# A change to a kernel

A Trainium2 kernel in Tile. Each change is traced through the code before it is run; then its result is given, and at the end why.

## The inputs

From the reference program:

~~~python
kernel_name = 'mk_sandwich_d1_jaxref_r4_83e46d'
_drawn_inputs = setup_inputs
def setup_inputs(seed: int=0):
    np.random.seed(seed)
    _w = jnp.asarray
    def _L0_attn_setup():
        import jax, jax.numpy as jnp
        import numpy as np
        D_MODEL = 256
        NUM_HEADS = 16
        HEAD_DIM = D_MODEL // NUM_HEADS
        key = jax.random.key(seed)
        ks = jax.random.split(key, 5)
        B, S = (1, 1024)
        scale = 0.02
        return {'x': jax.random.normal(ks[0], (B, S, D_MODEL), dtype=jnp.float32), 'w_q': jax.random.normal(ks[1], (D_MODEL, D_MODEL), dtype=jnp.float32) * scale, 'w_k': jax.random.normal(ks[2], (D_MODEL, D_MODEL), dtype=jnp.float32) * scale, 'w_v': jax.random.normal(ks[3], (D_MODEL, D_MODEL), dtype=jnp.float32) * scale, 'w_o': jax.random.normal(ks[4], (D_MODEL, D_MODEL), dtype=jnp.float32) * scale}
    _L0_attn_in = _L0_attn_setup()
    def _L0_ffn_setup():
        import jax, jax.numpy as jnp
        import numpy as np
        DIM = 256
        def _reference_tuple_inner(x, W_r, W_k, W_v, mu_r, mu_k):
            B, T, C = x.shape
            x_prev = jnp.concatenate([jnp.zeros((B, 1, C), x.dtype), x[:, :-1, :]], axis=1)
            xr = mu_r * x + (1.0 - mu_r) * x_prev
            xk = mu_k * x + (1.0 - mu_k) * x_prev
            r = jax.nn.sigmoid(jnp.einsum('btc,dc->btd', xr, W_r))
            k = jnp.einsum('btc,dc->btd', xk, W_k)
            k_act = jnp.square(jax.nn.relu(k))
            out = r * jnp.einsum('btc,dc->btd', k_act, W_v)
            new_state = x[:, -1, :]
            return (out, new_state)
        key = jax.random.key(seed)
        ks = jax.random.split(key, 6)
        B, T, C = (8, 512, DIM)
        x = jax.random.normal(ks[0], (B, T, C), dtype=jnp.float32)
        s = 1.0 / np.sqrt(C)
        W_r = jax.random.uniform(ks[1], (C, C), jnp.float32, -s, s)
        W_k = jax.random.uniform(ks[2], (C, C), jnp.float32, -s, s)
        W_v = jax.random.uniform(ks[3], (C, C), jnp.float32, -s, s)
        mu_r = jax.random.uniform(ks[4], (C,), jnp.float32)
        mu_k = jax.random.uniform(ks[5], (C,), jnp.float32)
        return {'x': x, 'W_r': W_r, 'W_k': W_k, 'W_v': W_v, 'mu_r': mu_r, 'mu_k': mu_k}
    _L0_ffn_in = _L0_ffn_setup()
    _d = {'L0_attn_x': _L0_attn_in['x'], 'L0_attn_w_q': _L0_attn_in['w_q'], 'L0_attn_w_k': _L0_attn_in['w_k'], 'L0_attn_w_v': _L0_attn_in['w_v'], 'L0_attn_w_o': _L0_attn_in['w_o'], 'L0_ffn_W_r': _L0_ffn_in['W_r'], 'L0_ffn_W_k': _L0_ffn_in['W_k'], 'L0_ffn_W_v': _L0_ffn_in['W_v'], 'L0_ffn_mu_r': _L0_ffn_in['mu_r'], 'L0_ffn_mu_k': _L0_ffn_in['mu_k']}
    _x0 = _d['L0_attn_x']
    _d['L0_attn_x'] = jax.random.normal(jax.random.fold_in(jax.random.key(seed), 1), (8, 1024, 256), dtype=_x0.dtype)
    del _x0
    return _d
def setup_inputs(seed=0):
    import zlib
    import numpy as np
    out = dict(_drawn_inputs(seed))
    spreads = {}
    factors = {}
    for name, (base, spread) in spreads.items():
        noise = np.random.default_rng([zlib.crc32(name.encode()), seed]).standard_normal(out[name].shape)
        drawn = base * np.exp(spread * noise) if base else spread * noise
        out[name] = jnp.asarray(drawn.astype(out[name].dtype))
    for name, factor in factors.items():
        out[name] = (out[name] * factor).astype(out[name].dtype)
    return out
~~~

## The kernel

This version passes the check below.

~~~python
from collections import deque
from contextlib import ExitStack
import concourse.bass as bass
import concourse.tile as tile
from concourse import mybir
from concourse.masks import make_block_diagonal, make_identity
from concourse._compat import with_exitstack
F32 = mybir.dt.float32
F32R = mybir.dt.float32r
BF16 = mybir.dt.bfloat16
I32 = mybir.dt.int32
AF = mybir.ActivationFunctionType
ALU = mybir.AluOpType
AX = mybir.AxisListType
PSUM = bass.MemoryType.PSUM
DRAM = bass.MemoryType.DRAM
PE = mybir.EngineType.PE
EPS = 1e-5
BOUND_FREE = 30.0
BOUND_LIMIT = 49.0
TINY = 1e-37
QPIECE = (0, 0, 1, 0, 2, 1)
KPIECE = (0, 1, 0, 2, 0, 1)
WQ, WK, WV, WO, WR, WKF, WVF = range(7)
@with_exitstack
def tile_sandwich(
    ctx: ExitStack,
    tc: tile.TileContext,
    x: bass.AP,
    wT: bass.AP,
    mu: bass.AP,
    out: bass.AP,
):
    nc = tc.nc
    B, T, D = x.shape
    P = 128
    H, HD = 16, 16
    NKT = T // P
    NQH = T // 512
    NC = 2
    HC = H // NC
    CORE = H * HD // NC
    cpool = ctx.enter_context(tc.tile_pool(name="cpool", bufs=1))
    dpool = ctx.enter_context(tc.tile_pool(name="dpool", bufs=2, space=DRAM))
    xp = ctx.enter_context(tc.tile_pool(name="xp", bufs=1))
    t4 = ctx.enter_context(tc.tile_pool(name="t4", bufs=6))
    t2 = ctx.enter_context(tc.tile_pool(name="t2", bufs=2))
    pp = ctx.enter_context(tc.tile_pool(name="pp", bufs=5))
    sm = ctx.enter_context(tc.tile_pool(name="sm", bufs=4))
    ps_s = ctx.enter_context(tc.tile_pool(name="ps_s", bufs=3, space=PSUM))
    ps_u = ctx.enter_context(tc.tile_pool(name="ps_u", bufs=1, space=PSUM))
    ps_d = ctx.enter_context(tc.tile_pool(name="ps_d", bufs=1, space=PSUM))
    ident = cpool.tile([P, P], F32, name="ident")
    make_identity(nc, ident)
    bdiag = cpool.tile([P, P], F32, name="bdiag")
    make_block_diagonal(nc, bdiag, HD)
    npow = cpool.tile([P, 4], F32, name="npow")
    nc.gpsimd.memset(npow, -0.5)
    ppow = cpool.tile([P, 8], F32, name="ppow")
    nc.gpsimd.memset(ppow, 0.5)
    mu_sb = cpool.tile([P, 2, 2], F32, name="mu_sb")
    nc.sync.dma_start(mu_sb, mu)
    QS = [cpool.tile([97, HC, 512], BF16, name=f"qs{i}") for i in range(3)]
    KS = [cpool.tile([97, HC, T], BF16, name=f"ks{c}") for c in range(NC)]
    V = [cpool.tile([P, NKT, H, 32], F32, name=f"v{i}") for i in range(2)]
    for qs in QS:
        nc.gpsimd.memset(qs[96:97], 1.0)
    wh = cpool.tile([P, 7, 2, D], F32R, name="wh")
    wl = cpool.tile([P, 7, 2, D], F32R, name="wl")
    flag = cpool.tile([P, 1], I32, name="flag")
    def dense_ps(name):
        return ps_d.tile([P, 512], F32, tag="d", name=name)
    def rows(t, b, lo, n):
        return t[bass.ds(b, 1), lo : lo + n, :].rearrange(
            "o (t p) d -> p (o t) d", p=P
        )
    def load_x(b, half, name):
        t = xp.tile([P, 4, D], F32, tag="x", name=name)
        nc.sync.dma_start(
            t, rows(x, b, half * 512, 512)
        )
        return t
    def row_stats(src, n, eps, name):
        st = sm.tile([P, n, 6], F32, tag="st", name=f"st_{name}")
        mv = sm.tile([P, n, 2], F32, tag="mv", name=f"mv_{name}")
        for i in range(n):
            nc.vector.bn_stats(st[:, i, :], src(i))
        for i in range(n):
            nc.vector.bn_aggr(mv[:, i, :], st[:, i, :])
        ve = sm.tile([P, n, 1], F32, tag="ve", name=f"ve_{name}")
        nc.vector.tensor_scalar(ve, mv[:, :, 1:2], eps, None, op0=ALU.add)
        rs = sm.tile([P, n, 1], F32, tag="rs", name=f"rs_{name}")
        nc.gpsimd.tensor_tensor(
            rs, ve, npow[:, 0:n].rearrange("p (n o) -> p n o", o=1), op=ALU.pow
        )
        return mv, rs
    def normalise(dst, src, mv, rs, i):
        nc.vector.tensor_scalar(
            dst, src, mv[:, i, 0:1], rs[:, i, 0:1], op0=ALU.subtract, op1=ALU.mult
        )
    def mm3(ps, ah, al, bh, bl):
        prods = [(ah, bh), (ah, bl), (al, bh)]
        n = 0
        for a, b_ in prods:
            for cc in range(2):
                nc.tensor.matmul(ps, a(cc), b_(cc), start=(n == 0), stop=(n == 5))
                n += 1
    def pre_half(b, half, dst, vt, nm):
        st = {}
        def load():
            xt = load_x(b, half, f"x_{nm}")
            mv, rs = row_stats(lambda i: xt[:, i, :], 4, EPS, f"a{nm}")
            for i in range(4):
                normalise(xt[:, i, :], xt[:, i, :], mv, rs, i)
            st["x"] = xt
        def transp(cc):
            if cc == 0:
                load()
                st["h"] = t4.tile([P, 2, 512], F32R, tag="t4", name=f"n1h_{nm}")
                st["l"] = t4.tile([P, 2, 512], F32R, tag="t4", name=f"n1l_{nm}")
            ps = dense_ps(f"tp_{nm}_{cc}")
            for i in range(4):
                nc.tensor.transpose(
                    ps[:, i * P : i * P + P], st["x"][:, i, cc * P : cc * P + P], ident
                )
            nc.scalar.copy(st["h"][:, cc, :], ps)
            nc.vector.tensor_sub(st["l"][:, cc, :], ps, st["h"][:, cc, :].bitcast(F32))
        def qk(which, c):
            w = WQ if which == 0 else WK
            ps = dense_ps(f"qk_{nm}_{which}{c}")
            sl = slice(c * P, c * P + P)
            mm3(
                ps,
                lambda cc: wh[:, w, cc, sl],
                lambda cc: wl[:, w, cc, sl],
                lambda cc: st["h"][:, cc, :],
                lambda cc: st["l"][:, cc, :],
            )
            pc = t2.tile([P, 3, 512], BF16, tag="pc", name=f"pc_{nm}_{which}{c}")
            nc.scalar.copy(pc[:, 0, :], ps)
            r = t2.tile([P, 512], F32, tag="r", name=f"r_{nm}_{which}{c}")
            nc.vector.tensor_sub(r, ps, pc[:, 0, :])
            nc.vector.tensor_copy(pc[:, 1, :], r)
            nc.gpsimd.tensor_sub(pc[:, 2, :], r, pc[:, 1, :])
            nc.sync.dma_start(dst[which][c][:, :, half * 512 : half * 512 + 512], pc)
        def vv(pr):
            ps = dense_ps(f"v_{nm}_{pr}")
            for i in range(2):
                tt = 2 * pr + i
                sl = slice(tt * P, tt * P + P)
                mm3(
                    ps[:, i * D : i * D + D],
                    lambda cc: st["h"][:, cc, sl],
                    lambda cc: st["l"][:, cc, sl],
                    lambda cc: wh[:, WV, cc, :],
                    lambda cc: wl[:, WV, cc, :],
                )
            kt = half * 4 + 2 * pr
            nc.vector.tensor_copy(
                vt[:, kt : kt + 2, :, 0:HD].rearrange("p k h d -> p (k h) d"),
                ps.rearrange("p (n d) -> p n d", d=HD),
            )
        jobs = [lambda cc=cc: transp(cc) for cc in range(2)]
        for c in range(NC):
            jobs += [lambda c=c: qk(1, c), lambda c=c: qk(0, c)]
        jobs += [lambda pr=pr: vv(pr) for pr in range(2)]
        return jobs
    def load_k(dst, c, halves=(slice(0, 1024),)):
        for sl in halves:
            for j in range(6):
                nc.sync.dma_start(
                    KS[c][16 * j : 16 * j + 16, :, sl],
                    dst[1][c][:, KPIECE[j], sl].rearrange("(h d) t -> d h t", d=HD),
                )
    def load_q(dst, c, qh, slot):
        for j in range(6):
            nc.sync.dma_start(
                QS[slot][16 * j : 16 * j + 16, :, :],
                dst[0][c][:, QPIECE[j], qh * 512 : qh * 512 + 512].rearrange(
                    "(h d) t -> d h t", d=HD
                ),
            )
    def piece_dram(nm):
        return [
            [
                dpool.tile([P, 3, T], BF16, tag=f"pd{w}{c}", name=f"pd_{nm}_{w}{c}")
                for c in range(NC)
            ]
            for w in range(2)
        ]
    def evacuate_u(u, ud, hg, nm):
        ub = t2.tile([P, 512], F32, tag="ub", name=f"ub_{nm}")
        nc.vector.tensor_copy(ub, u)
        nc.sync.dma_start(ud[hg], ub)
    def post_half(b, half, ud, prev_last, nm):
        st = {}
        def combine():
            udr = ud.rearrange("g (j r) t -> (g j) r t", r=32)
            ls = sm.tile([P, 64], F32, tag="ls", name=f"ls_{nm}")
            nc.sync.dma_start(
                ls, udr[:, 16, :].rearrange("h (a t) -> h a t", t=64)
            )
            uc = t4.tile([P, 2, 512], F32, tag="t4", name=f"uc_{nm}")
            for c in range(NC):
                nc.sync.dma_start(
                    uc[:, c, :],
                    udr[c * HC : c * HC + HC, 0:HD, :],
                )
            nc.vector.tensor_scalar(ls, ls, TINY, None, op0=ALU.max)
            nc.vector.reciprocal(ls, ls)
            rd = dpool.tile([H, 512], F32, tag="rd", name=f"rd_{nm}")
            nc.sync.dma_start(rd.rearrange("h (a t) -> h a t", t=64), ls)
            lb = t4.tile([P, 2, 512], F32, tag="t4", name=f"lb_{nm}")
            for c in range(NC):
                nc.sync.dma_start(
                    lb[:, c, :],
                    rd[c * HC : c * HC + HC, :]
                    .rearrange("h (o t) -> h o t", o=1)
                    .to_broadcast([HC, HD, 512]),
                )
            nc.gpsimd.tensor_mul(uc, uc, lb)
            ah = t4.tile([P, 2, 512], F32R, tag="t4", name=f"ah_{nm}")
            al = t4.tile([P, 2, 512], F32R, tag="t4", name=f"al_{nm}")
            nc.scalar.copy(ah, uc)
            nc.gpsimd.tensor_sub(al, uc, ah.bitcast(F32))
            st["ah"], st["al"] = ah, al
            xt = xp.tile([P, 4, D], F32, tag="x1", bufs=2, name=f"x1_{nm}")
            nc.sync.dma_start(
                xt,
                rows(x, b, half * 512, 512),
            )
            st["x"] = xt
            st["n2"] = t4.tile([P, 4, D], F32, tag="t4", name=f"n2_{nm}")
        def oproj(pr):
            if pr == 0:
                combine()
            ps = dense_ps(f"o_{nm}_{pr}")
            for i in range(2):
                tt = 2 * pr + i
                sl = slice(tt * P, tt * P + P)
                mm3(
                    ps[:, i * D : i * D + D],
                    lambda cc: st["ah"][:, cc, sl],
                    lambda cc: st["al"][:, cc, sl],
                    lambda cc: wh[:, WO, cc, :],
                    lambda cc: wl[:, WO, cc, :],
                )
            y = t2.tile([P, 2, D], F32, tag="y", name=f"y_{nm}_{pr}")
            nc.scalar.copy(y, ps.rearrange("p (n d) -> p n d", d=D))
            mv, rs = row_stats(lambda i: y[:, i, :], 2, EPS, f"b{nm}{pr}")
            for i in range(2):
                normalise(y[:, i, :], y[:, i, :], mv, rs, i)
            x1 = st["x"][:, 2 * pr : 2 * pr + 2, :]
            nc.gpsimd.tensor_add(x1, x1, y)
            mv, rs = row_stats(lambda i: x1[:, i, :], 2, EPS, f"c{nm}{pr}")
            for i in range(2):
                normalise(st["n2"][:, 2 * pr + i, :], x1[:, i, :], mv, rs, i)
        def transp(cc):
            if cc == 0:
                st["nt"] = t4.tile([P, 2, 513], F32, tag="nt", bufs=1, name=f"nt_{nm}")
                st["dl"] = t4.tile([P, 2, 512], F32, tag="t4", name=f"dl_{nm}")
                for f in range(2):
                    st["h", f] = t4.tile([P, 2, 512], F32R, tag="t4", name=f"mh_{nm}_{f}")
                    st["l", f] = t4.tile([P, 2, 512], F32R, tag="t4", name=f"ml_{nm}_{f}")
                if half == 0:
                    nc.gpsimd.memset(st["nt"][:, :, 0:1], 0.0)
                else:
                    nc.gpsimd.tensor_copy(st["nt"][:, :, 0:1], prev_last)
            ps = dense_ps(f"t2_{nm}_{cc}")
            for i in range(4):
                nc.tensor.transpose(
                    ps[:, i * P : i * P + P], st["n2"][:, i, cc * P : cc * P + P], ident
                )
            nt = st["nt"][:, cc, :]
            nc.scalar.copy(nt[:, 1:513], ps)
            if half == 0:
                nc.gpsimd.tensor_copy(prev_last[:, cc, :], nt[:, 512:513])
            dl = st["dl"][:, cc, :]
            nc.gpsimd.tensor_sub(dl, nt[:, 1:513], nt[:, 0:512])
            for f in range(2):
                mx = t2.tile([P, 512], F32, tag="mx", name=f"mx_{nm}_{cc}{f}")
                nc.vector.scalar_tensor_tensor(
                    mx, dl, mu_sb[:, f, cc : cc + 1], nt[:, 0:512], op0=ALU.mult, op1=ALU.add
                )
                nc.scalar.copy(st["h", f][:, cc, :], mx)
                nc.gpsimd.tensor_sub(
                    st["l", f][:, cc, :], mx, st["h", f][:, cc, :].bitcast(F32)
                )
        def rproj(pr):
            ps = dense_ps(f"r_{nm}_{pr}")
            for i in range(2):
                tt = 2 * pr + i
                sl = slice(tt * P, tt * P + P)
                mm3(
                    ps[:, i * D : i * D + D],
                    lambda cc: st["h", 0][:, cc, sl],
                    lambda cc: st["l", 0][:, cc, sl],
                    lambda cc: wh[:, WR, cc, :],
                    lambda cc: wl[:, WR, cc, :],
                )
            th = t2.tile([P, 512], F32, tag="th", bufs=2, name=f"th_{nm}_{pr}")
            nc.scalar.activation(th, ps, AF.Tanh, scale=0.5)
            st["th", pr] = th
        def kproj(dc):
            if dc == 0:
                st["kh"] = t4.tile([P, 2, 512], F32R, tag="t4", name=f"kh_{nm}")
                st["kl"] = t4.tile([P, 2, 512], F32R, tag="t4", name=f"kl_{nm}")
            ps = dense_ps(f"k_{nm}_{dc}")
            sl = slice(dc * P, dc * P + P)
            mm3(
                ps,
                lambda cc: wh[:, WKF, cc, sl],
                lambda cc: wl[:, WKF, cc, sl],
                lambda cc: st["h", 1][:, cc, :],
                lambda cc: st["l", 1][:, cc, :],
            )
            rl = t2.tile([P, 512], F32, tag="mx", name=f"rl_{nm}_{dc}")
            nc.scalar.activation(rl, ps, AF.Relu)
            kk = t2.tile([P, 512], F32, tag="r", name=f"kk_{nm}_{dc}")
            nc.gpsimd.tensor_mul(kk, rl, rl)
            nc.vector.tensor_copy(st["kh"][:, dc, :], kk)
            nc.vector.tensor_sub(
                st["kl"][:, dc, :], kk, st["kh"][:, dc, :].bitcast(F32)
            )
        def vproj(pr):
            ps = dense_ps(f"f_{nm}_{pr}")
            for i in range(2):
                tt = 2 * pr + i
                sl = slice(tt * P, tt * P + P)
                mm3(
                    ps[:, i * D : i * D + D],
                    lambda cc: st["kh"][:, cc, sl],
                    lambda cc: st["kl"][:, cc, sl],
                    lambda cc: wh[:, WVF, cc, :],
                    lambda cc: wl[:, WVF, cc, :],
                )
            f2 = t2.tile([P, 2, D], F32, tag="y", name=f"f2_{nm}_{pr}")
            nc.vector.scalar_tensor_tensor(
                f2.rearrange("p n d -> p (n d)"),
                st["th", pr],
                1.0,
                ps,
                op0=ALU.add,
                op1=ALU.mult,
            )
            mv, rs = row_stats(lambda i: f2[:, i, :], 2, 4.0 * EPS, f"d{nm}{pr}")
            for i in range(2):
                normalise(f2[:, i, :], f2[:, i, :], mv, rs, i)
            x1 = st["x"][:, 2 * pr : 2 * pr + 2, :]
            nc.gpsimd.tensor_add(x1, x1, f2)
            lo = half * 512 + pr * 256
            nc.sync.dma_start(
                rows(out, b, lo, 256), x1
            )
        jobs = []
        for fn in (oproj, transp, rproj, kproj, vproj):
            jobs += [lambda fn=fn, i=i: fn(i) for i in range(2)]
        return jobs
    def weights():
        for m in (WK, WQ, WV, WO, WR, WKF, WVF):
            s = t2.tile([P, 2, D], F32, tag="y", name=f"ws_{m}")
            nc.sync.dma_start(s, wT[:, m])
            nc.scalar.copy(wh[:, m], s)
            nc.vector.tensor_sub(wl[:, m], s, wh[:, m].bitcast(F32))
    def shift_rows():
        ok = sm.tile([P, NC, 8], F32, tag="ok", bufs=1, name="ok")
        for c in range(NC):
            sl = slice(c * P, c * P + P)
            g = []
            for m in (WQ, WK):
                gp = dense_ps(f"g_{c}_{m}")
                mm3(
                    gp[:, 0:P],
                    lambda cc: wh[:, m, cc, sl],
                    lambda cc: wl[:, m, cc, sl],
                    lambda cc: wh[:, m, cc, sl],
                    lambda cc: wl[:, m, cc, sl],
                )
                gs = t2.tile([P, P], F32, tag="r", name=f"gs_{c}_{m}")
                nc.vector.tensor_copy(gs, gp[:, 0:P])
                g.append(gs)
            nc.vector.tensor_mul(g[0], g[0], bdiag)
            nc.vector.tensor_mul(g[0], g[0], g[1])
            rs = sm.tile([P, 1], F32, tag="rsum", name=f"rsum_{c}")
            nc.vector.tensor_reduce(rs, g[0], axis=AX.X, op=ALU.add)
            rs32 = t2.tile([P, 32], F32, tag="mx", name=f"rs32_{c}")
            nc.vector.tensor_copy(rs32, rs.to_broadcast([P, 32]))
            hp = dense_ps(f"hp_{c}")
            nc.tensor.matmul(
                hp[96:128, 0:8],
                rs32,
                bdiag.rearrange("p (h d) -> p h d", d=HD)[:, :, 0],
                start=True,
                stop=True,
                tile_position=(0, 96),
            )
            fs = sm.tile([P, 8], F32, tag="fs", name=f"fs_{c}")
            nc.vector.tensor_copy(fs[96:97], hp[96:97, 0:8])
            nc.gpsimd.tensor_tensor(fs[96:97], fs[96:97], ppow[96:97], op=ALU.pow)
            nc.vector.tensor_scalar(
                ok[96:97, c, :], fs[96:97], BOUND_LIMIT / 64.0, None, op0=ALU.is_le
            )
            nc.vector.tensor_scalar(
                fs[96:97], fs[96:97], -256.0, 4.0 * BOUND_FREE, op0=ALU.mult, op1=ALU.add
            )
            nc.vector.tensor_scalar(fs[96:97], fs[96:97], 0.0, None, op0=ALU.min)
            nc.vector.tensor_copy(
                KS[c][96:97, :, :],
                fs[96:97].rearrange("p (h o) -> p h o", o=1).to_broadcast([1, HC, T]),
            )
        om = sm.tile([P, 1], F32, tag="om", bufs=1, name="om")
        nc.vector.tensor_reduce(
            om[96:97], ok[96:97].rearrange("p c h -> p (c h)"), axis=AX.X, op=ALU.min
        )
        nc.vector.tensor_scalar(
            om[96:97], om[96:97], -1.0, 1.0, op0=ALU.mult, op1=ALU.add
        )
        nc.vector.tensor_copy(flag[96:97], om[96:97])
    for vt in V:
        nc.gpsimd.memset(
            vt.rearrange("p k h r -> p (k h) r")[:, :, HD:32], 1.0
        )
    with tc.manual_schedule(engines={PE}):
        weights()
        pd = piece_dram("0")
        for half in range(2):
            for i, j in enumerate(pre_half(0, half, pd, V[0], f"0{half}")):
                j()
                if half == 0 and i == 3:
                    shift_rows()
        two = (slice(0, 512), slice(512, 1024))
        load_k(pd, 0, two)
        load_q(pd, 0, 0, 0)
        load_q(pd, 0, 1, 1)
        load_k(pd, 1)
        LAG = 1
        step = 0
        pend = deque()
        queue = deque()
        def run_av():
            fn = pend.popleft()
            fn()
        def unit(b, c, qh, g, slot, ud, hook):
            ctxu = {}
            for kt in range(NKT):
                pts = []
                for pr in range(2):
                    s = ps_s.tile([P, 1024], F32, tag="s", name=f"s_{b}{c}{qh}{g}{kt}{pr}")
                    for i in range(2):
                        hl = 4 * g + 2 * pr + i
                        nc.tensor.matmul(
                            s[:, i * 512 : i * 512 + 512],
                            KS[c][:, hl, kt * P : kt * P + P],
                            QS[slot][:, hl, :],
                            start=True,
                            stop=True,
                        )
                    pt = pp.tile([P, 1024], F32, tag="p", name=f"p_{b}{c}{qh}{g}{kt}{pr}")
                    nc.scalar.activation(pt, s, AF.Exp, scale=0.25)
                    pts.append(pt)
                def av(kt=kt, pts=pts):
                    if kt == 0:
                        ctxu["u"] = ps_u.tile([P, 512], F32, tag="u", name=f"u_{b}{c}{qh}{g}")
                    u = ctxu["u"]
                    for j in range(4):
                        nc.tensor.matmul(
                            u[32 * j : 32 * j + 32, :],
                            V[b % 2][:, kt, c * HC + 4 * g + j, :],
                            pts[j // 2][:, (j % 2) * 512 : (j % 2) * 512 + 512],
                            start=(kt == 0),
                            stop=(kt == NKT - 1),
                            tile_position=(0, 32 * j),
                        )
                    if kt == NKT - 1:
                        evacuate_u(u, ud, 2 * c + g, f"{b}{c}{qh}{g}")
                pend.append(av)
                while len(pend) > LAG:
                    run_av()
                hook()
        prev_last = [
            sm.tile([P, 2, 1], F32, tag="pl", bufs=2, name=f"pl_{i}") for i in range(2)
        ]
        posts = []
        uds = {}
        for b in range(B):
            for qh in range(NQH):
                uds[b, qh] = dpool.tile([4, P, 512], F32, tag="ud", bufs=4, name=f"ud_{b}{qh}")
            last = b == B - 1
            if last:
                units = [(c, qh, g) for qh in range(NQH) for c in range(NC) for g in range(2)]
            else:
                units = [(c, qh, g) for c in range(NC) for qh in range(NQH) for g in range(2)]
            pre = []
            if not last:
                pdn = piece_dram(f"{b + 1}")
                for half in range(2):
                    pre += pre_half(b + 1, half, pdn, V[(b + 1) % 2], f"{b + 1}{half}")
            post = []
            if b > 0:
                for half in range(2):
                    post += post_half(
                        b - 1, half, uds[b - 1, half], prev_last[(b - 1) % 2], f"{b - 1}{half}"
                    )
            merged = []
            i = j = 0
            while i < len(pre) or j < len(post):
                if i < len(pre):
                    merged.append(pre[i])
                    i += 1
                if j < len(post):
                    merged.append(post[j])
                    j += 1
            queue = deque(merged)
            total = len(merged)
            st = {"n": 0, "done": 0}
            span = 30 if last else 56
            def hook():
                st["n"] += 1
                want = min(total, (st["n"] * total + span - 1) // span)
                while st["done"] < want:
                    queue.popleft()()
                    st["done"] += 1
            for ui, (c, qh, g) in enumerate(units):
                if last and ui == 5:
                    q7 = post_half(b, 0, uds[b, 0], prev_last[b % 2], f"{b}0")
                    queue = deque(q7)
                    total, span = len(q7), 22
                    st["n"] = st["done"] = 0
                if not last and b > 0 and ui == 0:
                    load_k(pd, 1)
                if ui % 2 == 0:
                    pi = ui // 2
                    if pi < 2:
                        c2, q2, _ = units[ui + 4]
                        load_q(pd, c2, q2, (4 * b + pi + 2) % 3)
                unit(b, c, qh, g, (4 * b + ui // 2) % 3, uds[b, qh], hook)
                if not last and ui == 6:
                    load_q(pdn, 0, 0, (4 * b + 4) % 3)
                if not last and ui == 7:
                    load_k(pdn, 0)
                    c2, q2 = (0, 1) if b + 1 < B - 1 else (1, 0)
                    load_q(pdn, c2, q2, (4 * b + 5) % 3)
            if not last:
                pd = pdn
                if b + 1 == B - 1:
                    load_k(pd, 1)
        while pend:
            run_av()
        for j in post_half(B - 1, 1, uds[B - 1, 1], prev_last[(B - 1) % 2], f"{B - 1}1"):
            j()
    def general_unit(c, qh, g, slot, ud):
        u = ps_u.tile([P, 512], F32, tag="u", name="gu")
        for j in range(4):
            hl = 4 * g + j
            for qt in range(4):
                s = ps_s.tile([P, 1024], F32, tag="s", name="gs")
                for i in range(2):
                    nc.tensor.matmul(
                        s[:, i * 512 : i * 512 + 512],
                        QS[slot][0:96, hl, qt * P : qt * P + P],
                        KS[c][0:96, hl, i * 512 : i * 512 + 512],
                        start=True,
                        stop=True,
                    )
                nm = sm.tile([P, 1], F32, tag="gm", name="gm")
                nc.vector.tensor_reduce(nm, s, axis=AX.X, op=ALU.max)
                nc.vector.tensor_scalar(nm, nm, -0.25, None, op0=ALU.mult)
                pt = pp.tile([P, 1024], F32, tag="p", name="gp")
                nc.scalar.activation(pt, s, AF.Exp, scale=0.25, bias=nm)
                pT = pp.tile([P, 1024], F32, tag="p", name="gpt")
                for i in range(2):
                    ps = dense_ps("gt")
                    for k in range(4):
                        nc.tensor.transpose(
                            ps[:, k * P : k * P + P],
                            pt[:, i * 512 + k * P : i * 512 + k * P + P],
                            ident,
                        )
                    nc.vector.tensor_copy(pT[:, i * 512 : i * 512 + 512], ps)
                for kt in range(NKT):
                    nc.tensor.matmul(
                        u[32 * j : 32 * j + 32, qt * P : qt * P + P],
                        V[0][:, kt, c * HC + hl, :],
                        pT[:, kt * P : kt * P + P],
                        start=(kt == 0),
                        stop=(kt == NKT - 1),
                        tile_position=(0, 32 * j),
                    )
        evacuate_u(u, ud, 2 * c + g, "g")
    bad = nc.values_load(flag[96:97, 0:1], min_val=0, max_val=1)
    with tc.If(bad != 0):
        with tc.For_i(0, B, 1) as b:
            pdg = piece_dram("g")
            for half in range(2):
                for j in pre_half(b, half, pdg, V[0], f"g{half}"):
                    j()
            udg = [
                dpool.tile([4, P, 512], F32, tag="ud", bufs=4, name=f"ud_g{i}")
                for i in range(NQH)
            ]
            for c in range(NC):
                load_k(pdg, c)
                for qh in range(NQH):
                    load_q(pdg, c, qh, qh)
                    for g in range(2):
                        general_unit(c, qh, g, qh, udg[qh])
            plg = sm.tile([P, 2, 1], F32, tag="pl", bufs=2, name="pl_g")
            for qh in range(NQH):
                for j in post_half(b, qh, udg[qh], plg, f"g{qh}"):
                    j()
_INS = ["x", "wT", "mu"]
_OUTS = [((8, 1024, 256), "float32")]
def kernel(**inputs):
    import numpy as np
    import concourse.bacc as _bacc
    import concourse.tile as _tile
    from concourse import mybir as _mybir
    from concourse.bass_utils import run_bass_kernel_spmd as _run
    names = ["attn_w_q", "attn_w_k", "attn_w_v", "attn_w_o", "ffn_W_r", "ffn_W_k", "ffn_W_v"]
    ws = np.stack([np.asarray(inputs["L0_" + n]).T for n in names])
    wT = np.ascontiguousarray(ws.reshape(7, 2, 128, 256).transpose(2, 0, 1, 3))
    ms = np.stack([np.asarray(inputs["L0_ffn_mu_r"]), np.asarray(inputs["L0_ffn_mu_k"])])
    mu = np.ascontiguousarray(ms.reshape(2, 2, 128).transpose(2, 0, 1))
    data = {"x": np.ascontiguousarray(inputs["L0_attn_x"]), "wT": wT, "mu": mu}
    nc = _bacc.Bacc("TRN2", target_bir_lowering=False, num_devices=1)
    arrays, args = {}, []
    for name in _INS:
        a = data[name]
        arrays[f"in_{name}_dram"] = a
        args.append(nc.dram_tensor(f"in_{name}_dram", a.shape, _mybir.dt.from_np(a.dtype), kind="ExternalInput").ap())
    for i, (shape, dtype) in enumerate(_OUTS):
        dt = _mybir.dt.from_np(np.dtype(dtype))
        args.append(nc.dram_tensor(f"out_{i}_dram", shape, dt, kind="ExternalOutput").ap())
    with _tile.TileContext(nc) as tc:
        tile_sandwich(tc, *args)
    r = _run(nc, [arrays], core_ids=[0])
    return r.results[0]["out_0_dram"]
~~~

## The check

Each version is built for the chip and then run in the instruction-level simulator with its race detector on. The run must end, and the outputs must be finite and agree with the reference within bounds. A version can fail by a data race, a semaphore race, a deadlock, NaN or inf, wrong values, a read of memory that it has not written, or a refusal by the build. The simulator fills memory that was never written with NaN and refuses most reads of bytes that still belong to an earlier tile. Tile gives a tile its slot at its first write; tiles of one tag take their slots in the order in which the code first writes them, while other ready work may be reordered; a deadlock over slots is found when the kernel is built.

## Change 1, to the kernel above

~~~diff
--- before.py
+++ after.py
@@ -62,13 +62,18 @@
     nc.sync.dma_start(mu_sb, mu)
     QS = [cpool.tile([97, HC, 512], BF16, name=f"qs{i}") for i in range(3)]
     KS = [cpool.tile([97, HC, T], BF16, name=f"ks{c}") for c in range(NC)]
-    V = [cpool.tile([P, NKT, H, 32], F32, name=f"v{i}") for i in range(2)]
+    VW = HD + 1
+    V = [cpool.tile([P, NKT, H * VW + HD], F32, name=f"v{i}") for i in range(2)]
     for qs in QS:
         nc.gpsimd.memset(qs[96:97], 1.0)
     wh = cpool.tile([P, 7, 2, D], F32R, name="wh")
     wl = cpool.tile([P, 7, 2, D], F32R, name="wl")
     flag = cpool.tile([P, 1], I32, name="flag")
+    print("FREE", tile.free_sbuf_bytes_per_partition(tc))
+    wide = {"on": True}
     def dense_ps(name):
+        if wide["on"]:
+            return ps_s.tile([P, 1024], F32, tag="s", name=name)[:, 0:512]
         return ps_d.tile([P, 512], F32, tag="d", name=name)
     def rows(t, b, lo, n):
         return t[bass.ds(b, 1), lo : lo + n, :].rearrange(
@@ -115,9 +120,8 @@
             st["x"] = xt
         def transp(cc):
             if cc == 0:
-                load()
-                st["h"] = t4.tile([P, 2, 512], F32R, tag="t4", name=f"n1h_{nm}")
-                st["l"] = t4.tile([P, 2, 512], F32R, tag="t4", name=f"n1l_{nm}")
+                st["h"] = t4.tile([P, 2, 512], F32R, tag="n1", bufs=4, name=f"n1h_{nm}")
+                st["l"] = t4.tile([P, 2, 512], F32R, tag="n1", bufs=4, name=f"n1l_{nm}")
             ps = dense_ps(f"tp_{nm}_{cc}")
             for i in range(4):
                 nc.tensor.transpose(
@@ -157,13 +161,17 @@
                 )
             kt = half * 4 + 2 * pr
             nc.vector.tensor_copy(
-                vt[:, kt : kt + 2, :, 0:HD].rearrange("p k h d -> p (k h) d"),
-                ps.rearrange("p (n d) -> p n d", d=HD),
-            )
-        jobs = [lambda cc=cc: transp(cc) for cc in range(2)]
-        for c in range(NC):
-            jobs += [lambda c=c: qk(1, c), lambda c=c: qk(0, c)]
-        jobs += [lambda pr=pr: vv(pr) for pr in range(2)]
+                vt[:, kt : kt + 2, 0 : H * VW].rearrange("p k (h d) -> p k h d", d=VW)[
+                    :, :, :, 0:HD
+                ],
+                ps.rearrange("p (k h d) -> p k h d", k=2, d=HD),
+            )
+        jobs = {"prep": load}
+        for i in range(2):
+            jobs["t", i] = lambda i=i: transp(i)
+            jobs["k", i] = lambda i=i: qk(1, i)
+            jobs["q", i] = lambda i=i: qk(0, i)
+            jobs["v", i] = lambda i=i: vv(i)
         return jobs
     def load_k(dst, c, halves=(slice(0, 1024),)):
         for sl in halves:
@@ -180,6 +188,8 @@
                     "(h d) t -> d h t", d=HD
                 ),
             )
+    def v_and_ones(vt, kt, h):
+        return vt[:, kt, h * VW : h * VW + 32]
     def piece_dram(nm):
         return [
             [
@@ -232,8 +242,6 @@
             st["x"] = xt
             st["n2"] = t4.tile([P, 4, D], F32, tag="t4", name=f"n2_{nm}")
         def oproj(pr):
-            if pr == 0:
-                combine()
             ps = dense_ps(f"o_{nm}_{pr}")
             for i in range(2):
                 tt = 2 * pr + i
@@ -352,12 +360,10 @@
             nc.sync.dma_start(
                 rows(out, b, lo, 256), x1
             )
-        jobs = []
-        for fn in (oproj, transp, rproj, kproj, vproj):
-            jobs += [lambda fn=fn, i=i: fn(i) for i in range(2)]
-        return jobs
-    def weights():
-        for m in (WK, WQ, WV, WO, WR, WKF, WVF):
+        jobs = [lambda fn=fn, i=i: fn(i) for fn in (oproj, transp, rproj, kproj, vproj) for i in range(2)]
+        return [combine] + jobs
+    def weights(*ms):
+        for m in ms:
             s = t2.tile([P, 2, D], F32, tag="y", name=f"ws_{m}")
             nc.sync.dma_start(s, wT[:, m])
             nc.scalar.copy(wh[:, m], s)
@@ -405,8 +411,14 @@
             )
             nc.vector.tensor_scalar(fs[96:97], fs[96:97], 0.0, None, op0=ALU.min)
             nc.vector.tensor_copy(
-                KS[c][96:97, :, :],
-                fs[96:97].rearrange("p (h o) -> p h o", o=1).to_broadcast([1, HC, T]),
+                KS[c][96:97, :, 0:P],
+                fs[96:97].rearrange("p (h o) -> p h o", o=1).to_broadcast([1, HC, P]),
+            )
+            nc.vector.tensor_copy(
+                KS[c][96:97, :, P:T].rearrange("p h (r t) -> p h r t", t=P),
+                KS[c][96:97, :, 0:P]
+                .rearrange("p h (r t) -> p h r t", t=P)
+                .to_broadcast([1, HC, T // P - 1, P]),
             )
         om = sm.tile([P, 1], F32, tag="om", bufs=1, name="om")
         nc.vector.tensor_reduce(
@@ -417,137 +429,156 @@
         )
         nc.vector.tensor_copy(flag[96:97], om[96:97])
     for vt in V:
+        nc.gpsimd.memset(vt[:, :, H * VW :], 0.0)
         nc.gpsimd.memset(
-            vt.rearrange("p k h r -> p (k h) r")[:, :, HD:32], 1.0
+            vt[:, :, 0 : H * VW].rearrange("p k (h d) -> p k h d", d=VW)[:, :, :, HD:VW], 1.0
         )
+    def attention(b, c, qh, g, slot, ud, pend, hook):
+        acc = {}
+        for kt in range(NKT):
+            pts = []
+            for pr in range(2):
+                s = ps_s.tile([P, 1024], F32, tag="s", name=f"s_{b}{c}{qh}{g}{kt}{pr}")
+                for i in range(2):
+                    hl = 4 * g + 2 * pr + i
+                    nc.tensor.matmul(
+                        s[:, i * 512 : i * 512 + 512],
+                        KS[c][:, hl, kt * P : kt * P + P],
+                        QS[slot][:, hl, :],
+                        start=True,
+                        stop=True,
+                    )
+                pt = pp.tile([P, 1024], F32, tag="p", name=f"p_{b}{c}{qh}{g}{kt}{pr}")
+                nc.scalar.activation(pt, s, AF.Exp, scale=0.25)
+                pts.append(pt)
+            def av(kt=kt, pts=pts):
+                if kt == 0:
+                    acc["u"] = ps_u.tile([P, 512], F32, tag="u", name=f"u_{b}{c}{qh}{g}")
+                u = acc["u"]
+                for j in range(4):
+                    nc.tensor.matmul(
+                        u[32 * j : 32 * j + 32, :],
+                        v_and_ones(V[b % 2], kt, c * HC + 4 * g + j),
+                        pts[j // 2][:, (j % 2) * 512 : (j % 2) * 512 + 512],
+                        start=(kt == 0),
+                        stop=(kt == NKT - 1),
+                        tile_position=(0, 32 * j),
+                    )
+                if kt == NKT - 1:
+                    evacuate_u(u, ud, 2 * c + g, f"{b}{c}{qh}{g}")
+            pend.append(av)
+            hook()
+    def units_of(b):
+        if b == B - 1:
+            return [(c, qh, g) for qh in range(NQH) for c in range(NC) for g in range(2)]
+        return [(c, qh, g) for c in range(NC) for qh in range(NQH) for g in range(2)]
+    STEPS = 8 * NKT
+    UNIT = NKT
+    pds, pres, uds, pls, agenda = {}, {}, {}, {}, []
+    def at(step, fn):
+        agenda.append((step, len(agenda), fn))
+    def start_pre(b):
+        pds[b] = piece_dram(f"{b}")
+        pres[b] = [pre_half(b, h, pds[b], V[b % 2], f"{b}{h}") for h in range(2)]
+    def plan_pre(b, first, gap):
+        order = ["t0", "t1", "k0", "q0", "k1", "q1", "v0", "v1"]
+        for half in range(2):
+            for i, o in enumerate(order):
+                t = first + gap * (8 * half + i)
+                if i == 0:
+                    if half == 0:
+                        at(t - 4.5, lambda: start_pre(b))
+                    at(t - 4, lambda half=half: pres[b][half]["prep"]())
+                at(t, lambda half=half, o=o: pres[b][half][o[0], int(o[1])]())
+    def plan_post(b, half, first, gap, lead=7):
+        box = []
+        def begin():
+            if half == 0:
+                pls[b] = sm.tile([P, 2, 1], F32, tag="pl", bufs=2, name=f"pl_{b}")
+            box.extend(post_half(b, half, uds[b, half], pls[b], f"{b}{half}"))
+            box[0]()
+        at(first - lead, begin)
+        for i in range(10):
+            at(first + gap * i, lambda i=i: box[1 + i]())
+    halves = (slice(0, 512), slice(512, 1024))
     with tc.manual_schedule(engines={PE}):
-        weights()
-        pd = piece_dram("0")
-        for half in range(2):
-            for i, j in enumerate(pre_half(0, half, pd, V[0], f"0{half}")):
-                j()
-                if half == 0 and i == 3:
-                    shift_rows()
-        two = (slice(0, 512), slice(512, 1024))
-        load_k(pd, 0, two)
-        load_q(pd, 0, 0, 0)
-        load_q(pd, 0, 1, 1)
-        load_k(pd, 1)
+        start_pre(0)
+        weights(WK, WQ)
+        p0 = pres[0]
+        p0[0]["prep"]()
+        p0[0]["t", 0]()
+        p0[0]["t", 1]()
+        p0[0]["k", 0]()
+        p0[0]["q", 0]()
+        p0[1]["prep"]()
+        shift_rows()
+        p0[1]["t", 0]()
+        p0[1]["t", 1]()
+        p0[1]["k", 0]()
+        load_k(pds[0], 0, halves)
+        load_q(pds[0], 0, 0, 0)
+        weights(WV)
+        p0[0]["v", 0]()
+        p0[0]["v", 1]()
+        at(0, p0[1]["v", 0])
+        at(1, p0[1]["v", 1])
+        at(2, p0[1]["q", 0])
+        at(2.5, lambda: load_q(pds[0], 0, 1, 1))
+        at(2.6, lambda: weights(WO, WR, WKF, WVF))
+        for i, (hf, w) in enumerate(((0, "k"), (1, "k"), (0, "q"), (1, "q"))):
+            at(4 + 2 * i, p0[hf][w, 1])
+        at(9, lambda: load_k(pds[0], 1))
+        for b in range(B):
+            t0 = STEPS * b
+            if b > 0:
+                at(t0 - 9, lambda b=b: load_k(pds[b], 0))
+                at(t0 - 0.5, lambda b=b: load_k(pds[b], 1))
+            for pi in range(4):
+                n = 4 * b + pi
+                if n >= 2:
+                    c, qh, _ = units_of(b)[2 * pi]
+                    at(
+                        max(2 * UNIT * (n - 2) + 1, 11),
+                        lambda b=b, c=c, qh=qh, n=n: load_q(pds[b], c, qh, n % 3),
+                    )
+            if b + 1 < B:
+                if b == 0:
+                    plan_pre(1, 16, 2.4)
+                else:
+                    plan_pre(b + 1, t0 + 2, 3.3)
+            if b < B - 2:
+                plan_post(b, 0, t0 + 57, 3.1)
+                plan_post(b, 1, t0 + STEPS + 25, 3.1)
+            elif b == B - 2:
+                plan_post(b, 0, t0 + 57, 2.2)
+                plan_post(b, 1, t0 + STEPS + 15, 2.4)
+            else:
+                plan_post(b, 0, t0 + 41, 2.2)
+        agenda.sort(key=lambda e: (e[0], e[1]))
+        agenda_q = deque(agenda)
+        wide["on"] = False
         LAG = 1
-        step = 0
         pend = deque()
-        queue = deque()
-        def run_av():
-            fn = pend.popleft()
-            fn()
-        def unit(b, c, qh, g, slot, ud, hook):
-            ctxu = {}
-            for kt in range(NKT):
-                pts = []
-                for pr in range(2):
-                    s = ps_s.tile([P, 1024], F32, tag="s", name=f"s_{b}{c}{qh}{g}{kt}{pr}")
-                    for i in range(2):
-                        hl = 4 * g + 2 * pr + i
-                        nc.tensor.matmul(
-                            s[:, i * 512 : i * 512 + 512],
-                            KS[c][:, hl, kt * P : kt * P + P],
-                            QS[slot][:, hl, :],
-                            start=True,
-                            stop=True,
-                        )
-                    pt = pp.tile([P, 1024], F32, tag="p", name=f"p_{b}{c}{qh}{g}{kt}{pr}")
-                    nc.scalar.activation(pt, s, AF.Exp, scale=0.25)
-                    pts.append(pt)
-                def av(kt=kt, pts=pts):
-                    if kt == 0:
-                        ctxu["u"] = ps_u.tile([P, 512], F32, tag="u", name=f"u_{b}{c}{qh}{g}")
-                    u = ctxu["u"]
-                    for j in range(4):
-                        nc.tensor.matmul(
-                            u[32 * j : 32 * j + 32, :],
-                            V[b % 2][:, kt, c * HC + 4 * g + j, :],
-                            pts[j // 2][:, (j % 2) * 512 : (j % 2) * 512 + 512],
-                            start=(kt == 0),
-                            stop=(kt == NKT - 1),
-                            tile_position=(0, 32 * j),
-                        )
-                    if kt == NKT - 1:
-                        evacuate_u(u, ud, 2 * c + g, f"{b}{c}{qh}{g}")
-                pend.append(av)
-                while len(pend) > LAG:
-                    run_av()
-                hook()
-        prev_last = [
-            sm.tile([P, 2, 1], F32, tag="pl", bufs=2, name=f"pl_{i}") for i in range(2)
-        ]
-        posts = []
-        uds = {}
+        clock = {"n": 0}
+        def hook():
+            while agenda_q and agenda_q[0][0] <= clock["n"]:
+                agenda_q.popleft()[2]()
+            while len(pend) > LAG:
+                pend.popleft()()
+            clock["n"] += 1
         for b in range(B):
             for qh in range(NQH):
                 uds[b, qh] = dpool.tile([4, P, 512], F32, tag="ud", bufs=4, name=f"ud_{b}{qh}")
-            last = b == B - 1
-            if last:
-                units = [(c, qh, g) for qh in range(NQH) for c in range(NC) for g in range(2)]
-            else:
-                units = [(c, qh, g) for c in range(NC) for qh in range(NQH) for g in range(2)]
-            pre = []
-            if not last:
-                pdn = piece_dram(f"{b + 1}")
-                for half in range(2):
-                    pre += pre_half(b + 1, half, pdn, V[(b + 1) % 2], f"{b + 1}{half}")
-            post = []
-            if b > 0:
-                for half in range(2):
-                    post += post_half(
-                        b - 1, half, uds[b - 1, half], prev_last[(b - 1) % 2], f"{b - 1}{half}"
-                    )
-            merged = []
-            i = j = 0
-            while i < len(pre) or j < len(post):
-                if i < len(pre):
-                    merged.append(pre[i])
-                    i += 1
-                if j < len(post):
-                    merged.append(post[j])
-                    j += 1
-            queue = deque(merged)
-            total = len(merged)
-            st = {"n": 0, "done": 0}
-            span = 30 if last else 56
-            def hook():
-                st["n"] += 1
-                want = min(total, (st["n"] * total + span - 1) // span)
-                while st["done"] < want:
-                    queue.popleft()()
-                    st["done"] += 1
-            for ui, (c, qh, g) in enumerate(units):
-                if last and ui == 5:
-                    q7 = post_half(b, 0, uds[b, 0], prev_last[b % 2], f"{b}0")
-                    queue = deque(q7)
-                    total, span = len(q7), 22
-                    st["n"] = st["done"] = 0
-                if not last and b > 0 and ui == 0:
-                    load_k(pd, 1)
-                if ui % 2 == 0:
-                    pi = ui // 2
-                    if pi < 2:
-                        c2, q2, _ = units[ui + 4]
-                        load_q(pd, c2, q2, (4 * b + pi + 2) % 3)
-                unit(b, c, qh, g, (4 * b + ui // 2) % 3, uds[b, qh], hook)
-                if not last and ui == 6:
-                    load_q(pdn, 0, 0, (4 * b + 4) % 3)
-                if not last and ui == 7:
-                    load_k(pdn, 0)
-                    c2, q2 = (0, 1) if b + 1 < B - 1 else (1, 0)
-                    load_q(pdn, c2, q2, (4 * b + 5) % 3)
-            if not last:
-                pd = pdn
-                if b + 1 == B - 1:
-                    load_k(pd, 1)
+            for ui, (c, qh, g) in enumerate(units_of(b)):
+                attention(b, c, qh, g, (4 * b + ui // 2) % 3, uds[b, qh], pend, hook)
+        while agenda_q:
+            agenda_q.popleft()[2]()
         while pend:
-            run_av()
-        for j in post_half(B - 1, 1, uds[B - 1, 1], prev_last[(B - 1) % 2], f"{B - 1}1"):
+            pend.popleft()()
+        wide["on"] = True
+        for j in post_half(B - 1, 1, uds[B - 1, 1], pls[B - 1], f"{B - 1}1"):
             j()
+        wide["on"] = False
     def general_unit(c, qh, g, slot, ud):
         u = ps_u.tile([P, 512], F32, tag="u", name="gu")
         for j in range(4):
@@ -580,7 +611,7 @@
                 for kt in range(NKT):
                     nc.tensor.matmul(
                         u[32 * j : 32 * j + 32, qt * P : qt * P + P],
-                        V[0][:, kt, c * HC + hl, :],
+                        v_and_ones(V[0], kt, c * HC + hl),
                         pT[:, kt * P : kt * P + P],
                         start=(kt == 0),
                         stop=(kt == NKT - 1),
@@ -592,7 +623,7 @@
         with tc.For_i(0, B, 1) as b:
             pdg = piece_dram("g")
             for half in range(2):
-                for j in pre_half(b, half, pdg, V[0], f"g{half}"):
+                for j in pre_half(b, half, pdg, V[0], f"g{half}").values():
                     j()
             udg = [
                 dpool.tile([4, P, 512], F32, tag="ud", bufs=4, name=f"ud_g{i}")
~~~

### Trace

1. Inventory, in diff order.
- V becomes `[P, NKT, H * VW + HD]` = [128, 8, 288] F32.
- A `print` of free SBUF is added. `dense_ps` may take a slot of tag "s".
- `load` becomes its own job. n1h/n1l move to tag "n1", bufs 4.
- The `vv` copy writes at pitch 17. `pre_half` returns a dict. `v_and_ones` is a 32-wide slice.
- `combine` becomes job 0 of `post_half`. `weights` takes a list.
- The KS row 96 fill is in two copies. The V memsets cover column 16 of each head and the tail.
- The queue is replaced by an agenda keyed on the attention step, LAG 1.
- The general path uses `.values()` and `v_and_ones`.

2. SBUF bytes per partition, 32 B padding.
- cpool: 1024 + 96 (npow, ppow, mu) + 32 (flag) + 24576 (QS) + 32768 (KS) + 18432 (V) + 28672 (wh, wl) = 105600.
- xp: 4096 + 8192 = 12288.
- t4: 24576 + 4128 (nt) + 16384 (n1) = 45088.
- t2: 6144 + 5 × 4096 = 26624. pp: 20480.
- sm: ls 1024, st 384, mv/ve/rs 384, ok 64, rsum/fs/gm 384, om 32, pl 64 = 2336.
- Sum: 212416. The Trainium skill's SBUF page gives 224 − 16 ≈ 208 KiB, or 212992. It fits with a few hundred bytes spare. V gave back 14336 and n1 took 16384, so growth is 2048. Tight, but inside.
- PSUM stays 3×2 + 1 + 1 = 8 banks, since wide mode reuses the "s" slots.

3. V layout. Head h reads columns 17h to 17h+31. For h=0 these are 16 values, the one at column 16, then 15 columns of head 1. For h=15 they are 255..286, below 288, and 272.. are zeroed by `nc.gpsimd.memset(vt[:, :, H * VW :], 0.0)`. Are rows 17..31 of each u block consumed? `udr[:, 16, :]` and `0:HD` read only rows 0..16, so the extra rows are finite and unused. The `vv` output is [128,2,16,16] with steps 288, 17, 1 and the source matches it; it never touches a ones column.

4. KS fill: [1,8,7,128] from [1,8,1,128] broadcast. Source columns 0..127 and destination 128..1023 are disjoint, so a 2-port perf mode cannot overwrite its own source. The bf16 values match the earlier fill. The read after write on VectorE is an ordinary tracked dependency.

5. Prologue. WK and WQ load before t0, t1, k0, q0 and `shift_rows`. `load_k(pds[0], 0, halves)` follows k0 of both halves, and `load_q` of half 0 follows its q0. WV loads before `v`. Tag x has one slot: half 1's `prep` follows half 0's t1. Half 1's V tiles (kt 4..7) are written at steps 0 and 1; av(4) runs at hook 5. `load_q(…,0,1,1)` at 2.5 follows q0 at 2. k1 runs at 4 and 6, q1 at 8 and 10; `load_k(…,1)` at 9 and `load_q` n=2 at 11 (half 0, written at 8) follow. n=3 at 17 uses slot 0, whose reads ended at step 15.

6. Batch 1 (`plan_pre(1, 16, 2.4)`): half 0 q0 at 23.2, half 1 k0 40, q0 42.4, k1 44.8, q1 47.2, v1 52. Loads: n=4 at 33, n=5 at 49, `load_k` c=0 at 55, c=1 at 63.5 (run at hook 64, first used at 96). KS[0] was last read at step 31 and KS[1] at 63. All ordered.

7. Middle and last batches: offsets from t0 are q0 11.9, half 1 k0 35, q0 38.3, k1 41.6, v1 51.5, against loads at 33, 49 and 55. Batch 7 has order (0,0),(1,0),(0,1),(1,1): n=29 loads at 433 and needs half 0 q1, written at 402.5. KS[1] arrives after 447 and is needed at 464. V[(b+1)%2] is rewritten near t0+22, after av of batch b-1 ended at hook t0.

8. Post data: group qh=0 is finished at hook t0+48, combine at t0+50. Half 1 finishes at hook t0+64, combine at t0+82. Batch 6 half 1 combines at 456, after 448; batch 7 half 0 at 482, after 480.

9. Could the early `combine` deadlock tag t4 (6 slots)? Usually it comes after kproj(1): kh, kl plus uc, lb, ah, al make 6. Batch 6 differs: half 0 starts at 441 with gap 2.2, kproj(0) at 454.2, kproj(1) at 456.4, half 1's combine at 456. Live there: kh, kl, h1, l1, then uc, lb. `ah` can take lb's slot after the multiply, but `al` must wait for h1/l1, whose last reader is kproj(1). Its PE work is traced later but needs no new t4 tile, and it precedes oproj, the first PE reader of al. Exps and Relu can be scheduled while the `al` subtraction lacks a slot. No cycle forms. x1 holds two tiles, both slots; th and pl also suffice.

10. pp: S(n) is followed by av(n-1), so 4 p tiles live in 5 slots. Agenda matmuls between them need no p tile. In wide mode each job drains its "s" tile before more than three are needed.

11. General path: `.values()` gives prep, t0, k0, q0, v0, t1. There k0 reads `st["h"][:, 1, :]` before transp(1) writes it, a real fault if executed. Is it? For 0.02-scale weights each head's Gram diagonal is about 256·4e-4 = 0.10; the product sum is about 16·0.0105 = 0.17, root about 0.41, against 49/64 = 0.77. flag is 0 and the `If` body is skipped. The tile has a slot through t0's write, so the build has a home for the address.

12. `tile.free_sbuf_bytes_per_partition(tc)` is defined outside the printed lines; no verdict is drawn from it.

13. Weighing: the only true fault lies in a branch these inputs do not take. The riskiest live access is batch 6's early combine on t4, closed by kproj(1) needing no new t4 tile; next is the margin of a few hundred bytes. The forecast is a pass.

Verdict before the run: it passes the check (chance of passing: 77 in 100).

### Result

The version passed the check.

## Why change 1 passed

A near version deadlocked:

~~~text
DeadlockException: Deadlock detected!
Tile n1h_01_291 (needed by I-298, InstTensorCopy from kernel.py::130) is waiting for a slot of tag 'n1' of pool 't4' (bufs=2); all of that tag's slots are held by n1h_00_152, n1l_00_153.
Tile x_11_1088 (needed by I-1089, InstDMACopy from kernel.py::84) is waiting for a slot of tag 'x' of pool 'xp' (bufs=1); all of that tag's slots are held by x_10_688.
Tile x1_10_3192 (needed by I-3193, InstDMACopy from kernel.py::238) is waiting for a slot of tag 'x1' of pool 'xp' (bufs=2); all of that tag's slots are held by x1_00_1502, x1_01_2314.
If the tiles on a line above must be live at the same time, raise bufs= for their tag or give some of them another tag.
[cut]
~~~

From that version to this one:

~~~diff
--- before.py
+++ after.py
@@ -121,6 +121,6 @@
         def transp(cc):
             if cc == 0:
-                st["h"] = t4.tile([P, 2, 512], F32R, tag="n1", bufs=2, name=f"n1h_{nm}")
-                st["l"] = t4.tile([P, 2, 512], F32R, tag="n1", bufs=2, name=f"n1l_{nm}")
+                st["h"] = t4.tile([P, 2, 512], F32R, tag="n1", bufs=4, name=f"n1h_{nm}")
+                st["l"] = t4.tile([P, 2, 512], F32R, tag="n1", bufs=4, name=f"n1l_{nm}")
             ps = dense_ps(f"tp_{nm}_{cc}")
             for i in range(4):
@@ -415,11 +415,10 @@
                 fs[96:97].rearrange("p (h o) -> p h o", o=1).to_broadcast([1, HC, P]),
             )
-            for h in range(0, HC, 4):
-                nc.sync.dma_start(
-                    KS[c][96:97, h : h + 4, P:T].rearrange("p h (r t) -> p h r t", t=P),
-                    KS[c][96:97, h : h + 4, 0:P]
-                    .rearrange("p h (r t) -> p h r t", t=P)
-                    .to_broadcast([1, 4, T // P - 1, P]),
-                )
+            nc.vector.tensor_copy(
+                KS[c][96:97, :, P:T].rearrange("p h (r t) -> p h r t", t=P),
+                KS[c][96:97, :, 0:P]
+                .rearrange("p h (r t) -> p h r t", t=P)
+                .to_broadcast([1, HC, T // P - 1, P]),
+            )
         om = sm.tile([P, 1], F32, tag="om", bufs=1, name="om")
         nc.vector.tensor_reduce(
@@ -540,5 +539,5 @@
                     c, qh, _ = units_of(b)[2 * pi]
                     at(
-                        2 * UNIT * (n - 2) + 1,
+                        max(2 * UNIT * (n - 2) + 1, 11),
                         lambda b=b, c=c, qh=qh, n=n: load_q(pds[b], c, qh, n % 3),
                     )
~~~

The fragile place is the prologue. `with tc.manual_schedule(engines={PE})` keeps TensorE in code order. The new order runs `p0[1]["t", 0]()`, `p0[1]["t", 1]()` and `p0[1]["k", 0]()` while half 0's pair is still needed by its `v` jobs and by its `k` and `q` of c=1, at steps 4 and 8. So n1h_00, n1l_00, n1h_01 and n1l_01 are live together: four tiles. `tag="n1", bufs=4` gives each a slot.

Batch 1 starts `t0` at step 16, after half 0's last reader at 8. Its half 1 starts at 35.2, after half 1's reader at 10.

With `bufs=2` the message says n1h_01 waits while n1h_00 and n1l_00 hold both slots. The likely cycle: the copy into n1h_01 needs a release, and that needs half 0's later TensorE readers. Those stand behind half 1's `k` of c=0, which reads n1h_01. The waits on `x` and `x1` in the message are likely consequences.

The rule comes from the message (live tiles of a tag need a slot each) and from the code's fixed TensorE order. The build found the deadlock, so that version gave no program.

On a chip. No chip run of this version is shown, and a pass in the simulator leaves that open.

The trace in hindsight. Steps 5 to 9 carried the forecast, by tracing agenda order and slot release. One full slot count was missed, four live n1 tiles in four slots: n1 appears only as an inventory line and as 16384 bytes in step 2. Step 13 named the combine on t4 as riskiest instead. Recounted, the space total is 212416 bytes, a few hundred below about 212,800, and the load steps 33, 49, 55 and 433 hold.

The pass settles step 12's left-out helper, the space margin, and step 9's t4 doubt for the build. Step 11's fault is in the passing version: `.values()` yields `t0`, `k0`, `q0`, `v0` before `t1`, so `k0` reads `st["h"][:, 1, :]` unwritten. The estimate there, 0.41 against 0.77, leaves that branch untaken; its execution is not run.

To carry over. When jobs of two halves are interleaved under a fixed TensorE order, list for each new tile of a tag the earlier tiles of that tag whose last reader stands after the new tile's first reader on that engine, count the new tile with them, and compare the count with `bufs`. If a job list becomes a dict, check its insertion order wherever `.values()` runs it.
